# A change to a kernel

A Trainium2 kernel in raw Bass. Each change is traced through the code before it is run; then its result is given, and at the end why.

## The inputs

From the reference program:

~~~python
kernel_name = 'mk_recurrent_d2_jaxref_r8_6eb784'
~~~

The reference program's inputs, by name, type and shape:

~~~text
L0_attn_x: float32 [4, 256, 256]
L0_attn_W_qkv: float32 [768, 256]
L0_attn_W_out: float32 [256, 256]
L0_ffn_lut: float32 [16]
L0_ffn_gate_idx: int32 [688, 256]
L0_ffn_up_idx: int32 [688, 256]
L0_ffn_down_idx: int32 [256, 688]
L1_attn_Wq: float32 [256, 256]
L1_attn_Wk: float32 [256, 256]
L1_attn_Wv: float32 [256, 256]
L1_attn_Wo: float32 [256, 256]
L1_ffn_gate_w: float32 [64, 256]
L1_ffn_w_gate: float32 [64, 176, 256]
L1_ffn_w_up: float32 [64, 176, 256]
L1_ffn_w_down: float32 [64, 256, 176]
L1_ffn_sh_gate: float32 [352, 256]
L1_ffn_sh_up: float32 [352, 256]
L1_ffn_sh_down: float32 [256, 352]
~~~

## The kernel

This version passes the check below. Parts that the changes do not touch are left out, as marked.

~~~python
from contextlib import ExitStack
import concourse.bass as bass
from concourse import mybir
P = 128
F32 = mybir.dt.float32
BF16 = mybir.dt.bfloat16
I32 = mybir.dt.int32
U32 = mybir.dt.uint32
ALU = mybir.AluOpType
ACT = mybir.ActivationFunctionType
AX = mybir.AxisListType
B, S, D = 4, 256, 256
N = B * S
NT = N // P
DC = D // P
HALF = 512
NH = N // HALF
HEAD0 = 16
OUT0_SCALE = HEAD0 ** -0.5
ATT_EPS = 1e-9
LN_EPS = 1e-5
INTER = 688
LUT = 16
PIECES = 3
F_END = (P, 2 * P, 3 * P, 4 * P, INTER - P // 2, INTER)
FT = len(F_END)
QKV_ORDER = [2, 3, 0, 1, 4, 5]
HEAD1 = 8
E = 64
TOPK = 6
CAP = 2 * (-(-N * TOPK // E))
F = 176
FS = 352
FST = -(-FS // P)
ROW = D + 2
FA = 112
FC = F - FA
REST = CAP - P
PAIRS = E // 2
UNROLL = 4
TURNS = PAIRS // UNROLL
QUARTERS = 4
BY_PE = TOPK - 2
FAR = 65536.0
STRUCK = -2.0
def fsize(t):
    return F_END[t] - (F_END[t - 1] if t else 0)
def fstart(t):
    return F_END[t] - fsize(t)
def fssize(t):
    return min(P, FS - t * P)
def program(nc, x_d, wqkv_d, wout_d, lut_d, guidx_d, didx_d, wq_d, wk_d, wv_d, wo_d,
            gate_d, wgu_d, wda_d, wdc_d, shg_d, shu_d, shd_d, out_d, stage=2):
    ctx = ExitStack()
    with ctx:
        def sb(name, shape, dt=F32):
            return ctx.enter_context(nc.sbuf_tensor(name, shape, dt))
        def sem(name):
            return ctx.enter_context(nc.semaphore(name))
        ps = ctx.enter_context(nc.psum_tensor("ps", [P, 8, 512], F32))
# ... lines 61 to 65 left out
        R = sb("R", [P, 12900])
        gu_idx = R[:, 0:2752].bitcast(I32).rearrange("p (c o) -> p c o", c=DC)
        didx = R[:, 2752:4288].bitcast(I32).rearrange("p (f o) -> p f o", f=FT)
        onehot0 = R[:, 4288:5312].bitcast(BF16).rearrange("p (b n) -> p b n", b=2)
        bidx = R[:, 5312:6688].bitcast(BF16).rearrange("p (c o) -> p c o", c=DC)
        bdidx = R[:, 6688:7456].bitcast(BF16)
        dmask = R[:, 7456:9760].bitcast(BF16).rearrange("p (b n) -> p b n", b=3)
        diag = R[:, 9760:9760 + LUT * PIECES * P // 2].bitcast(BF16).rearrange("p (k i m) -> p k i m", k=LUT, i=PIECES)
        rows = R[:, 0:NT * TOPK * ROW].rearrange("p (t k r) -> p t k r", t=NT, k=TOPK)
        A = sb("A", [P, 9760])
        q_sb = A[:, 0:2048].rearrange("p (c n) -> p c n", c=DC)
# ... lines 77 to 89 left out
        H = sb("H", [P, 6144])
        wqkv = H[:, 0:1536].rearrange("p (c m) -> p c m", c=DC)
        h0 = H[:, :].rearrange("p (f n) -> p f n", f=FT)
# ... lines 93 to 96 left out
        W = sb("W", [P, 4288])
        wgu0 = W[:, 0:2752].rearrange("p (c o) -> p c o", c=DC)
        wd0 = W[:, 2752:4288].rearrange("p (f o) -> p f o", f=FT)
# ... lines 100 to 106 left out
        L = sb("L", [P, 4096])
        keep = L[:, 0:1024]
        silu0 = L[:, 1024:2048].rearrange("p (b n) -> p b n", b=2)
# ... lines 110 to 117 left out
        ring = sb("ring", [P, UNROLL, 2 * DC * 2 * F + 3 * D])
        rgu = [ring[:, u, 0:2 * DC * 2 * F].rearrange("p (e c m) -> p e c m", e=2, c=DC) for u in range(UNROLL)]
        rda = [ring[:, u, 1408:1920].rearrange("p (e d) -> p e d", e=2) for u in range(UNROLL)]
        rdc = [ring[:, u, 1920:2176] for u in range(UNROLL)]
        parts = R[:, 0:NT * TOPK * D].rearrange("p (t k d) -> p t k d", t=NT, k=TOPK)
        zeros = sb("zeros", [P, 2 * ROW])
        gatew = sb("gatew", [P, DC, E])
        before = sb("before", [P, P], BF16)
        ones = sb("ones", [P, P], BF16)
        ie = sb("ie", [P, E])
        first_slot = sb("first_slot", [P, E])
        token = sb("token", [P, NT, TOPK])
# ... lines 130 to 141 left out
        count = sb("count", [P, E])
# ... lines 143 to 146 left out
        lut = sb("lut", [P, LUT])
        lut_b = sb("lut_b", [P, PIECES, LUT], BF16)
        lut_p = sb("lut_p", [P, PIECES, LUT])
        lut_r = sb("lut_r", [P, 2, LUT])
        ident = sb("ident", [P, P])
        ident_b = sb("ident_b", [P, P], BF16)
        s_xin = [sem(f"s_xin{t}") for t in range(NT // 2)]
        s_wqkv = sem("s_wqkv")
        s_wout = sem("s_wout")
        s_lut = sem("s_lut")
        s_gidx = [sem(f"s_gidx{n}") for n in range(2)]
        s_didx = sem("s_didx")
        s_pool = sem("s_pool")
        s_ident = sem("s_ident")
        s_keep = sem("s_keep")
# ... lines 162 to 174 left out
        s_dec = sem("s_dec")
        s_bidx = sem("s_bidx")
        s_dmask = sem("s_dmask")
        s_diag = sem("s_diag")
        s_dused = sem("s_dused")
        s_wd = sem("s_wd")
        s_scan = sem("s_scan")
        s_prod = sem("s_prod")
        s_sg0 = sem("s_sg0")
        s_gu = sem("s_gu")
        s_up = sem("s_up")
        s_h = sem("s_h")
        s_d = sem("s_d")
        s_o = sem("s_o")
# ... lines 189 to 239 left out
        out_t = out_d.rearrange("b (t p) d -> p (b t) d", p=P)
        CUT = [(0, 4 * P), (4 * P, 8 * P), (8 * P, 2 * INTER)]
        GU = [(f, hf) for f in range(FT) for hf in range(NH)]
        WD_BANKS = FT * D // 512
        BETWEEN = [
            {8: (None,), 9: (None,), 10: (None,), 11: (None,), 12: (None,), 13: (None,), 14: (None,), 15: (None,)},
            {1: (None,), 2: (None,), 3: (None,), 4: (None,), 5: (None,), 6: (None,), 7: (None,), 8: (None,)},
            {},
        ]
        half = [slice(hf * HALF, (hf + 1) * HALF) for hf in range(NH)]
        TH = NT // NH
        JOBS = ([(kind, i) for hf in range(NH) for kind, i in [("qk", hf * TH + t) for t in range(TH)]
                 + [("v", c * NH + hf) for c in range(DC)]] + [("score", b) for b in range(B)]
                + [("vmix", b) for b in range(B)] + [("mixed", b) for b in range(B)] + [("shared", b) for b in range(B)])
        BY_DVE = ("vmix",)
        EARLY = TH + DC
        POSITIONS_BEFORE = {("qk", TH): 0, ("score", 0): 1}
        ROOT_BEFORE = ("v", 0)
        def bank_of(j):
            return j % 2 if j < EARLY else j % 4
        def bank_free(eng, j):
            earlier = [i for i in range(j) if bank_of(i) == bank_of(j)]
            if earlier:
                by_dve = JOBS[earlier[-1]][0] in BY_DVE
                n = sum((kind in BY_DVE) == by_dve for kind, _ in JOBS[:earlier[-1] + 1])
                eng.wait_ge(s_fd if by_dve else s_fa, n)
        GU1 = [(f, hf) for f in range(FST) for hf in range(NH)]
        slots = nc.dram_tensor("slots", (E * CAP, ROW), F32, kind="Internal").ap()
        parts_d = nc.dram_tensor("parts", (TOPK * N, D), F32, kind="Internal").ap()
        slots_p = slots.rearrange("(q e s) r -> q e s r", e=2, s=CAP)
        parts_t = parts_d.rearrange("(k t p) d -> p t k d", p=P, k=TOPK)
        SCAT = NT * TOPK
        block = ctx.enter_context(nc.Block())
        def turns(eng, body):
            with eng.Fori(0, TURNS - 1) as i:
                body(i * UNROLL, i, False)
            body((TURNS - 1) * UNROLL, TURNS - 1, True)
        def up_of(f, j):
            m = fsize(f)
            return ps[0:m, 2 * (j % 2) + 1] if f < FT - 1 else ps[m:2 * m, 2 * (j % 2)]
        def slots_in(e, n):
            return ps[:, e].rearrange("p (c n) -> p c n", c=DC)[:, :, 0:n]
        def full_of(eng, pair):
            both = eng.value_load(kinds[P - 1:P, bass.ds(pair, 1)], min_val=0, max_val=3)
            return both > 1, eng.snap(both % 2, min_val=0, max_val=1) > 0
        def full_number(eng, pair, e):
            return eng.value_load(sizes[P - 1:P, bass.ds(2 * pair + e, 1)], min_val=0, max_val=PAIRS)
        def by_size(eng, full, step):
            with eng.If(full):
                step(P, REST)
            with eng.Else():
                step(P, 0)
        def linker(eng, s):
            n = [0]
            def link(ins):
                n[0] += 1
                ins.then_inc(s, 1)
                eng.wait_ge(s, n[0])
            return link
        @block.sync
        def _(sp):
            for t in range(0, NT, 2):
                sp.dma_start(x_sb[:, t:t + 2], x_t[:, t:t + 2]).then_inc(s_xin[t // 2], 16)
            guidx_c = guidx_d.rearrange("(c p) o -> p c o", p=P)
            sp.dma_start(gu_idx[:, :, 0:CUT[0][1]], guidx_c[:, :, 0:CUT[0][1]]).then_inc(s_gidx[0], 16)
            sp.dma_start(wqkv, wqkv_d.rearrange("(c p) m -> p c m", p=P)).then_inc(s_wqkv, 16)
            sp.dma_start(gu_idx[:, :, CUT[0][1]:], guidx_c[:, :, CUT[0][1]:]).then_inc(s_gidx[1], 16)
            sp.dma_start(didx[:, 0:FT - 2],
                         didx_d[0:(FT - 2) * P].rearrange("(f p) o -> p f o", p=P)).then_inc(s_didx, 16)
            sp.wait_ge(s_pad, 1)
            for f in (FT - 2, FT - 1):
                sp.dma_start(didx[0:fsize(f), f], didx_d[fstart(f):F_END[f]]).then_inc(s_didx, 16)
            sp.dma_start(wout[:], wout_d.rearrange("(c p) m -> p c m", p=P)).then_inc(s_wout, 16)
            if stage == 0:
                sp.wait_ge(s_x1, NT // 2)
# ... lines 315 to 318 left out
            RP = E * CAP // P
            sp.dma_start(slots.rearrange("(p a b) r -> p a (b r)", p=P, b=2),
                         zeros[:].unsqueeze(1).broadcast_to((P, RP // 2, 2 * ROW))).then_inc(s_fill, 16)
            PR = TOPK * N // P
# ... lines 323 to 325 left out
            def load_weights(q, u):
                sp.dma_start(rgu[u], wgu_d[q]).then_inc(s_we[u], 16)
                sp.dma_start(rda[u][0:FA], wda_d[q]).then_inc(s_we[u], 16)
                sp.dma_start(rdc[u], wdc_d[q]).then_inc(s_we[u], 16)
            def load_slots(q, b, full):
                for e in range(2):
                    def load(first, rest):
                        sp.dma_start(xe[0:first, b, e, 0], slots_p[q, e, 0:first]).then_inc(s_xe[b], 16)
                        if rest:
                            sp.dma_start(xe[0:rest, b, e, 1], slots_p[q, e, P:CAP]).then_inc(s_xe[b], 16)
                        else:
                            sp.sem_inc(s_xe[b], 16)
                    by_size(sp, full[e], load)
            for u in range(UNROLL):
                load_weights(u, u)
            sp.wait_ge(s_gu, len(GU))
            sp.dma_start(wqk[:, :, 0:D], wq_d.rearrange("(c p) m -> p c m", p=P)).then_inc(s_w1a, 16)
            sp.dma_start(wqk[:, :, D:2 * D], wk_d.rearrange("(c p) m -> p c m", p=P)).then_inc(s_w1a, 16)
# ... lines 344 to 353 left out
            for b in range(UNROLL):
                load_slots(b, b, first_full if b == 0 else full_of(sp, b))
            def body(q, turn, last):
                for u in range(UNROLL):
                    if not last:
                        sp.wait_ge(s_te, 2 * q + (2 * u + 2))
                        sp.wait_ge(s_meta, 2 * q + (2 * u + 2))
                        load_slots(q + (u + UNROLL), u, full_of(sp, q + (u + UNROLL)))
                        sp.wait_ge(s_de, 2 * q + (2 * u + 2))
                        load_weights(q + (u + UNROLL), u)
# ... lines 364 to 366 left out
            for t in range(NT):
                sp.dma_start(parts[:, t], parts_t[:, t]).then_inc(s_part[t], 16)
            for i in range(QUARTERS):
                sp.wait_ge(s_res, i + 1)
# ... lines 371 to 373 left out
        def _(pool):
            link = linker(pool, s_pool)
            link(pool.memset(ident[:], 0.0))
            pool.affine_select(out=ident[:], in_=ident[:], compare_op=ALU.not_equal, fill=1.0, base=0,
                               pattern=[[-1, P]], channel_multiplier=1).then_inc(s_ident, 1)
            pool.wait_ge(s_ident, 1)
            pool.memset(didx[:, FT - 2:], 0).then_inc(s_pad, 1)
            pool.wait_ge(s_pad, 1)
            link(pool.memset(h0[fsize(FT - 1):, FT - 1], 0.0))
            link(pool.memset(keep, 1.0))
            pool.memset(keep.rearrange("p (b s) -> p b s", b=B)[:, :, 0:1], 0.0).then_inc(s_keep, 1)
            if stage:
# ... lines 386 to 390 left out
                pool.iota(ie[:], pattern=[[1, E]], base=0, channel_multiplier=0, allow_small_or_imprecise_dtypes=True)
                pool.iota(first_slot[:], pattern=[[CAP, E]], base=0, channel_multiplier=0,
                          allow_small_or_imprecise_dtypes=True)
                pool.iota(token[:], pattern=[[P, NT], [N, TOPK]], base=-int(FAR), channel_multiplier=1,
                          allow_small_or_imprecise_dtypes=True).then_inc(s_cst1, 1)
            link(pool.tensor_copy(ident_b[:], ident[:]))
            pool.wait_ge(s_lut, 16)
            left = lut[:]
            for i in range(PIECES):
# ... lines 400 to 404 left out
            for k in range(LUT):
                for i in range(PIECES):
                    ins = pool.tensor_scalar(diag[:, k, i], ident_b[:], lut_p[:, i, k:k + 1], None, ALU.mult)
                ins.then_inc(s_diag, 1)
            for j, (f, hf) in enumerate(GU):
                m = fsize(f)
                h = h0[0:m, f, half[hf]]
                pool.wait_ge(s_up, j + 1)
                pool.tensor_tensor(h, h, silu0[0:m, j % 2], ALU.mult).then_inc(s_h, 1)
            for hf in range(NH):
                for c in range(DC):
                    pool.wait_ge(s_scan, c + 1)
                    q = q_sb[:, c, half[hf]]
                    pool.tensor_tensor(k_sb[:, c, half[hf]], k_sb[:, c, half[hf]], q, ALU.mult)
                    pool.tensor_tensor(kv_sb[:, c, half[hf]], kv_sb[:, c, half[hf]], q, ALU.mult).then_inc(s_prod, 1)
            for i in range(NT // 2):
                pool.wait_ge(s_sg0, i + 1)
                x_i = x_sb[:, 2 * i:2 * i + 2]
                pool.tensor_tensor(x_i, x_i, gate0[:, 2 * i:2 * i + 2], ALU.add).then_inc(s_x1, 1)
            if not stage:
                return
# ... lines 426 to 437 left out
            def put(e, pair, u):
                def rows_of(first, rest):
                    pool.wait_ge(s_ya, 2 * pair + (e + 3))
                    for j, m, s in ((0, first, s_add[u][e]), (1, rest, s_more[u][e])):
                        if m:
                            pool.sem_inc(s_go)
                            pool.indirect_dma_start(
                                out=parts_d, in_=ye[0:m, u, e, j],
                                out_offset=bass.IndirectOffsetOnAxis(ap=target[0:m, u, e, j:j + 1], axis=0),
                                in_offset=None, bounds_check=TOPK * N - 1, oob_is_err=False
                            ).then_inc(s, 16)
                by_size(pool, full_number(pool, pair, e) > 0, rows_of)
            def landed(pair, b, n):
                for e in range(2):
                    def wait(first, rest):
                        pool.wait_ge(s_add[b][e], 16 * n)
                        pool.sem_inc(s_go)
                        if rest:
                            pool.wait_ge(s_more[b][e], 16 * number)
                            pool.sem_inc(s_go)
                    number = full_number(pool, pair, e)
                    by_size(pool, number > 0, wait)
                pool.sem_inc(s_added)
            def body(q, turn, last):
                for u in range(UNROLL):
                    for e in range(2):
                        put(e, q + u, u)
                    if u >= 2:
                        landed(q + (u - 2), u - 2, turn + 1)
                for u in (UNROLL - 2, UNROLL - 1):
                    landed(q + u, u, turn + 1)
# ... lines 469 to 471 left out
        def _(act):
            act.dma_start(lut[:], lut_d.rearrange("(a l) -> a l", a=1).broadcast_to((P, LUT))).then_inc(s_lut, 16)
            act.wait_ge(s_stat, 1)
            act.activation(rstd[:], rstd[:], ACT.Sqrt).then_inc(s_root, 1)
            for hf in range(NH):
                act.wait_ge(s_tr, TH * (hf + 1))
                act.copy(xT[:, 1, half[hf]], ps[:, 2 * hf + 1]).then_inc(s_xTb, 1)
            for lo, hi in CUT[1:]:
                act.wait_ge(s_gidx[1], 16)
                act.copy(bidx[:, :, lo:hi], gu_idx[:, :, lo:hi]).then_inc(s_bidx, 1)
            act.wait_ge(s_didx, 48)
            act.copy(bdidx, didx.rearrange("p f o -> p (f o)")).then_inc(s_bidx, 1)
            for i in range(2 * DC * NH):
                c, hf = i // NH % DC, i % NH
                relu, exp = ((k_sb, kv_sb), (q_sb, qe_sb))[i // (DC * NH)]
                act.wait_ge(s_qkv, i + 1)
                act.activation(exp[:, c, half[hf]], ps[:, 4 + i % 4], ACT.Relu, scale=-1.0).then_inc(s_neg, 1)
                act.wait_ge(s_neg, i + 1)
                act.activation(exp[:, c, half[hf]], exp[:, c, half[hf]], ACT.Exp, scale=-1.0)
                act.activation(relu[:, c, half[hf]], ps[:, 4 + i % 4], ACT.Relu).then_inc(s_e, 1)
            act.wait_ge(s_dused, LUT)
            act.copy(wd0.rearrange("p f o -> p (f o)"), ps[:, 0:WD_BANKS].rearrange("p b n -> p (b n)")).then_inc(s_wd, 1)
            for j, (f, hf) in enumerate(GU):
                m = fsize(f)
                act.wait_ge(s_gu, j + 1)
                if j >= 2:
                    act.wait_ge(s_h, j - 1)
                act.activation(silu0[0:m, j % 2], ps[0:m, 2 * (j % 2)], ACT.Silu)
                act.copy(h0[0:m, f, half[hf]], up_of(f, j)).then_inc(s_up, 1)
            def root(hf):
                ts = slice(hf * TH, (hf + 1) * TH)
                act.wait_ge(s_stat, hf + 2)
                act.activation(rstd[:, ts], rstd[:, ts], ACT.Sqrt).then_inc(s_root, 1)
            for i in range(NT // 2):
# ... lines 506 to 508 left out
                act.activation(gate0[:, 2 * i:2 * i + 2].rearrange("p t d -> p (t d)"), ps[:, 4 + i],
                               ACT.Silu).then_inc(s_g, 1)
            if not stage:
                return
            def take_xT1(hf):
                act.wait_ge(s_tr, NT + TH * (hf + 1))
                act.copy(xT[:, 1, half[hf]], ps[:, 2 * hf + 1]).then_inc(s_xTb, 1)
                if hf == 1:
                    act.copy(xT[:, 0, half[hf]], ps[:, 2 * hf]).then_inc(s_xTa, 1)
            def exponents(hf):
                act.wait_ge(s_sub, hf + 1)
                v = scores[:, hf * TH:(hf + 1) * TH]
                act.activation(v, v, ACT.Exp).then_inc(s_exp, 1)
            take_xT1(0)
            exponents(0)
            def take(j, out):
                act.wait_ge(s_job, j + 1)
                act.copy(out, ps[:, bank_of(j)]).then_inc(s_fa, 1)
            def take_slots(b, n, full):
                def take(first, rest):
                    act.wait_ge(s_te, n)
                    act.copy(xeT[:, b, 0, :, 0:first + rest], slots_in(0, first + rest)).then_inc(s_te0, 1)
                by_size(act, full, take)
            for j, (kind, n) in enumerate(JOBS):
# ... lines 533 to 561 left out
            def body(q, turn, last):
                full = full_of(act, q)
                for u in range(UNROLL):
# ... lines 565 to 568 left out
                        def silus(first, rest):
                            n = first + rest
                            act.wait_ge(s_gue, 2 * q + (2 * u + e + 1))
                            gates = ps[0:FA, 2 + 2 * e, 0:2 * CAP].rearrange("p (j n) -> p j n", j=2)
                            act.activation(sg[0:FA, b, e, :, 0:n], gates[:, :, 0:n], ACT.Silu).then_inc(s_se, 1)
# ... lines 574 to 576 left out
                    for e in range(2):
                        def weigh(first, rest):
                            act.wait_ge(s_de, 2 * q + (2 * u + e + 1))
                            act.wait_ge(s_added, q + (u + 1))
                            for j, m in ((0, first), (1, rest)):
                                if m:
                                    ins = act.activation(ye[0:m, u, e, j], ps[0:m, 6 + e, j * D:(j + 1) * D], ACT.Copy,
                                                         scale=weight[0:m, u, e, j:j + 1])
                            ins.then_inc(s_ya, 1)
                        by_size(act, full[e], weigh)
                    full = next_full
            act.sem_inc(s_ya, 2)
            turns(act, body)
            for i in range(QUARTERS):
                act.wait_ge(s_fin, i + 1)
                v = shared[:, 2 * i:2 * i + 2]
                act.activation(v, v, ACT.Silu).then_inc(s_gate1, 1)
        @block.tensor
        def _(pe):
            def transposes(xn, ready, tiles):
                for t in tiles:
                    pe.wait_ge(ready, t + 1)
                    for c in range(DC):
                        mm = pe.transpose(ps[:, 2 * (t // TH) + c, (t % TH) * P:(t % TH + 1) * P],
                                          xn(t)[:, c * P:(c + 1) * P], ident[:])
                    mm.then_inc(s_tr, 1)
# ... lines 603 to 615 left out
            for k in range(LUT):
                pe.wait_ge(s_dmask, k + 1)
                pe.wait_ge(s_diag, k + 1)
                for i in range(PIECES):
                    for n in range(WD_BANKS):
                        mm = pe.matmul(ps[:, n], diag[:, k, i], dmask[:, k % 3, n * 512:(n + 1) * 512],
                                       start=k == 0 and i == 0, stop=k == LUT - 1 and i == PIECES - 1)
                mm.then_inc(s_dused, 1)
            pe.wait_ge(s_wd, 1)
            for j, (f, hf) in enumerate(GU):
                m, lo = fsize(f), 2 * fstart(f)
                pe.wait_ge(s_dec, f // 2 + 1)
                if j >= 2:
                    pe.wait_ge(s_up, j - 1)
                for first, last, bank in ((0, m, 0), (m, 2 * m, 1)) if f < FT - 1 else ((0, 2 * m, 0),):
                    for c in range(DC):
                        mm = pe.matmul(ps[0:last - first, 2 * (j % 2) + bank], wgu0[:, c, lo + first:lo + last],
                                       xT[:, c, half[hf]], start=c == 0, stop=c == DC - 1)
                mm.then_inc(s_gu, 1)
            def logits(hf):
                tiles = range(hf * TH, (hf + 1) * TH)
                pe.wait_ge(s_gatew, 16)
                pe.wait_ge(s_xTa, NH + hf + 1)
                pe.wait_ge(s_xTb, NH + hf + 1)
                for t in tiles:
                    for c in range(DC):
                        mm = pe.matmul(ps[:, 4 + 2 * hf, t % TH * E:(t % TH + 1) * E], xT[:, c, t * P:(t + 1) * P],
                                       gatew[:, c], start=c == 0, stop=c == DC - 1)
                mm.then_inc(s_log, 1)
            def downs(tiles):
                for t in tiles:
                    for f in range(FT):
                        m = fsize(f) if f < FT - 1 else P
                        mm = pe.matmul(ps[:, 4 + t // 2, t % 2 * D:(t % 2 + 1) * D], h0[0:m, f, t * P:(t + 1) * P],
                                       wd0[0:m, f], start=f == 0, stop=f == FT - 1)
                    if t % 2:
                        mm.then_inc(s_d, 1)
            def outs(hf):
                pe.wait_ge(s_att, DC * (hf + 1))
                for t in range(hf * TH, (hf + 1) * TH):
                    for c in range(DC):
                        mm = pe.matmul(ps[:, t // 2, t % 2 * D:(t % 2 + 1) * D], kv_sb[:, c, t * P:(t + 1) * P],
                                       wout[:, c], start=c == 0, stop=c == DC - 1)
                    if t % 2:
                        mm.then_inc(s_o, 1)
            pe.wait_ge(s_kv, DC * NH)
            pe.wait_ge(s_wout, 16)
            pe.wait_ge(s_h, len(GU) - 1)
            downs(range(TH))
            pe.wait_ge(s_h, len(GU))
            downs(range(TH, TH + 2))
            outs(0)
# ... lines 668 to 673 left out
            def positions(hf):
                out = ps[:, 5 + 2 * hf, 0:TH * E]
                first, end = hf * TH, (hf + 1) * TH
                pe.wait_ge(s_mask, hf + 1)
                pe.matmul(out, before[:], chosen[:, first:end].rearrange("p t e -> p (t e)"), start=True, stop=False)
                for t in range(end - 1):
                    after = max(t + 1, first)
                    mm = pe.matmul(out[:, (after - first) * E:], ones[:],
                                   chosen[:, t:t + 1].broadcast_to((P, end - after, E)), start=False, stop=t == end - 2)
                mm.then_inc(s_pos, 1)
# ... lines 684 to 686 left out
            def transpose_slots(u, e, uses, full):
                def transpose(first, rest):
                    for j, m in ((0, first), (1, rest)):
                        if m:
                            for c in range(DC):
                                lo = (2 * c + j) * P
                                mm = pe.transpose(ps[:, e, lo:lo + P], xe[:, u, e, j, c * P:(c + 1) * P], ident[:])
                    mm.then_inc(s_te, 1)
                if e == 0:
                    pe.wait_ge(s_xe[u], 64 * uses)
                by_size(pe, full, transpose)
# ... lines 698 to 768 left out
                        def gate_up(first, rest):
                            n = first + rest
                            pe.wait_ge((s_te0, s_te1)[e], q + (u + 1))
                            for out, lo, m, s in ((ps[0:FA, 2 + 2 * e, 0:n], 0, FA, None),
                                                  (ps[:, 2 + 2 * e, CAP:CAP + n], 2 * FA, 2 * FC, s_gue),
                                                  (ps[0:FA, 3 + 2 * e, 0:n], FA, FA, s_ue)):
                                for c in range(DC):
                                    mm = pe.matmul(out, rgu[u][:, e, c, lo:lo + m], xeT[:, b, e, c, 0:n],
                                                   start=c == 0, stop=c == DC - 1)
                                if s is not None:
                                    mm.then_inc(s, 1)
# ... lines 780 to 785 left out
                        def down(first, rest):
                            if e == 0:
                                pe.wait_ge(s_ya, 2 * q + (2 * u + 2))
                            pe.wait_ge(s_he, 2 * q + (2 * u + e + 1))
                            for j, m in ((0, first), (1, rest)):
                                if m:
                                    out, slot = ps[0:m, 6 + e, j * D:(j + 1) * D], slice(j * P, j * P + m)
                                    pe.matmul(out, ha[0:FA, b, e, slot], rda[u][0:FA, e], start=True, stop=False)
                                    mm = pe.matmul(out, hc[:, b, e, slot], rdc[u], start=False, stop=True)
                            mm.then_inc(s_de, 1)
# ... lines 796 to 804 left out
        def _(dve):
            link = linker(dve, s_dve)
            def moments(ready, tiles):
                ts = slice(tiles[0], tiles[-1] + 1)
                for t in tiles:
                    ready(t)
                    ins = dve.bn_stats(stats[:, t], x_sb[:, t])
                link(ins)
                for t in tiles:
                    ins = dve.bn_aggr(mv[:, t], stats[:, t])
                link(ins)
                dve.tensor_scalar(rstd[:, ts], mv[:, ts, 1], LN_EPS, None, ALU.add).then_inc(s_stat, 1)
            def normalise(roots, tiles, out, done):
                ts = slice(tiles[0], tiles[-1] + 1)
                dve.wait_ge(s_root, roots)
                link(dve.reciprocal(rstd[:, ts], rstd[:, ts]))
                for t in tiles:
                    dve.tensor_scalar(out(t), x_sb[:, t], mv[:, t, 0:1], rstd[:, t:t + 1],
                                      ALU.subtract, ALU.mult).then_inc(done, 1)
            def take_xT(layer, hf):
                dve.wait_ge(s_tr, layer * NT + TH * (hf + 1))
                dve.tensor_copy(xT[:, 0, half[hf]], ps[:, 2 * hf]).then_inc(s_xTa, 1)
            moments(lambda t: dve.wait_ge(s_xin[t // 2], 16), range(NT))
            normalise(1, range(NT), lambda t: xn0[:, t], s_xn)
            for hf in range(NH):
                take_xT(0, hf)
            masks = iter(range(LUT))
            def mask_down():
                k = next(masks)
                if k == 0:
                    dve.wait_ge(s_bidx, 3)
                if k >= 3:
                    dve.wait_ge(s_dused, k - 2)
                dve.tensor_scalar(dmask[:, k % 3], bdidx, float(k), None, ALU.is_equal).then_inc(s_dmask, 1)
            def look_up(n, between):
                lo, hi = CUT[n]
                w = hi - lo
                idx, acc = (v[:, :, lo:hi] for v in (bidx, wgu0))
                def mask(k):
                    return onehot0[:, k % 2, 0:DC * w].rearrange("p (c o) -> p c o", c=DC)
                if n == 0:
                    link(dve.tensor_copy(idx, gu_idx[:, :, lo:hi]))
                else:
                    dve.wait_ge(s_bidx, n)
                    dve.wait_ge(s_dec, n)
                dve.tensor_scalar(acc, idx, 0.0, lut[:, 0:1], ALU.is_equal, ALU.mult)
                link(dve.tensor_scalar(mask(1), idx, 1.0, None, ALU.is_equal))
                for k in range(1, LUT):
                    if k + 1 < LUT:
                        dve.tensor_scalar(mask(k + 1), idx, float(k + 1), None, ALU.is_equal)
                    ins = dve.scalar_tensor_tensor(acc, mask(k), lut[:, k:k + 1], acc, ALU.mult, ALU.add)
                    if k < LUT - 1:
                        link(ins)
                    else:
                        ins.then_inc(s_dec, 1)
                    for _ in between.get(k, ()):
                        mask_down()
            dve.wait_ge(s_lut, 16)
            dve.wait_ge(s_gidx[0], 16)
            for n, between in enumerate(BETWEEN):
                look_up(n, between)
            def phi(relu, exp, c):
                link(dve.tensor_scalar(exp[:, c], exp[:, c], 1.0, -1.0, ALU.min, ALU.add))
                return dve.scalar_tensor_tensor(relu[:, c], exp[:, c], 1.0, relu[:, c], ALU.add, ALU.add)
            def times_k(c):
                for hf in range(NH):
                    i = 2 * DC * NH + c * NH + hf
                    dve.wait_ge(s_qkv, i + 1)
                    dve.tensor_tensor(kv_sb[:, c, half[hf]], ps[:, 4 + i % 4], k_sb[:, c, half[hf]],
                                      ALU.mult).then_inc(s_kv, 1)
            dve.wait_ge(s_e, 2 * DC * NH)
            dve.wait_ge(s_keep, 1)
            link(phi(k_sb, kv_sb, 0))
            times_k(0)
            link(phi(k_sb, kv_sb, 1))
            times_k(1)
            for c in range(DC):
                dve.wait_ge(s_kv, (c + 1) * NH)
                dve.tensor_tensor_scan(k_sb[:, c], keep, k_sb[:, c], 0.0, ALU.mult, ALU.add)
                dve.tensor_tensor_scan(kv_sb[:, c], keep, kv_sb[:, c], 0.0, ALU.mult, ALU.add)
                phi(q_sb, qe_sb, c).then_inc(s_scan, 1)
            def quotient(hf, c):
                v, w = k_sb[:, c, half[hf]], kv_sb[:, c, half[hf]]
                dve.wait_ge(s_prod, hf * DC + c + 1)
                link(dve.tensor_scalar(v, v, ATT_EPS, None, ALU.add))
                link(dve.reciprocal(v, v))
                dve.tensor_tensor(w, w, v, ALU.mult).then_inc(s_att, 1)
            def gated(i):
                gate = gate0[:, 2 * i:2 * i + 2].rearrange("p t d -> p (t d)")
                dve.wait_ge(s_g, i + 1)
                dve.wait_ge(s_o, i + 1)
                dve.scalar_tensor_tensor(gate, ps[:, i], OUT0_SCALE, gate, ALU.mult, ALU.mult).then_inc(s_sg0, 1)
            tiles_of = [range(hf * TH, (hf + 1) * TH) for hf in range(NH)]
            def x1_ready(t):
                dve.wait_ge(s_x1, t // 2 + 1)
            def row_of(t):
                return rows[:, t, 0, 0:D]
# ... lines 902 to 914 left out
            def logits_of(hf):
                return ps[:, 4 + 2 * hf, 0:TH * E].rearrange("p (t e) -> p t e", t=TH)
            def subtract_peak(hf):
                ts = slice(hf * TH, (hf + 1) * TH)
                dve.wait_ge(s_log, hf + 1)
                link(dve.tensor_reduce(peak[:, ts], logits_of(hf), AX.X, ALU.max))
                dve.tensor_tensor(scores[:, ts], logits_of(hf), peak[:, ts].unsqueeze(2).broadcast_to((P, TH, E)),
                                  ALU.subtract).then_inc(s_sub, 1)
# ... lines 923 to 937 left out
            def locate(hf):
                ts = slice(hf * TH, (hf + 1) * TH)
                for t in tiles_of[hf]:
                    ins = dve.max_index(top_i[:, t], top[:, t], scores[:, t])
                link(ins)
                link(dve.tensor_copy(top_f[:, ts], top_i[:, ts, 0:TOPK]))
                link(dve.tensor_tensor(onehot[:, ts].rearrange("p t k e -> p (t k) e"),
                                       ie[:].unsqueeze(1).broadcast_to((P, TH * TOPK, E)),
                                       top_f[:, ts].rearrange("p t k -> p (t k)").unsqueeze(2)
                                       .broadcast_to((P, TH * TOPK, E)), ALU.is_equal))
            def fill_rows(hf):
                ts = slice(hf * TH, (hf + 1) * TH)
                link(dve.tensor_reduce(total[:, ts], top[:, ts, 0:TOPK], AX.X, ALU.add))
                link(dve.tensor_scalar(total[:, ts], total[:, ts], 1e-20, None, ALU.add))
                link(dve.reciprocal(total[:, ts], total[:, ts]))
                dve.tensor_tensor(rows[:, ts, :, D + 1], top[:, ts, 0:TOPK],
                                  total[:, ts].unsqueeze(2).broadcast_to((P, TH, TOPK)), ALU.mult)
                dve.tensor_copy(rows[:, ts, :, D], token[:, ts])
# ... lines 956 to 1049 left out
                        def inners(first, rest):
                            n = first + rest
                            dve.wait_ge(s_se, 2 * q + (2 * u + e + 1))
                            dve.tensor_tensor(hc[e * FC:(e + 1) * FC, b, e, 0:n], ps[FC:2 * FC, 2 + 2 * e, CAP:CAP + n],
                                              sg[0:FC, b, e, 1, 0:n], ALU.mult)
                            dve.wait_ge(s_ue, 2 * q + (2 * u + e + 1))
                            dve.tensor_tensor(ha[0:FA, b, e, 0:n], ps[0:FA, 3 + 2 * e, 0:n], sg[0:FA, b, e, 0, 0:n],
                                              ALU.mult).then_inc(s_he, 1)
# ... lines 1058 to 1064 left out
            def finish(i):
                ts = quarter[i]
                dve.wait_ge(s_gate1, i + 1)
                link(dve.tensor_tensor(parts[:, ts, 0], shared[:, ts], mixed[:, ts], ALU.mult))
                dve.tensor_tensor(x_sb[:, ts], x_sb[:, ts], parts[:, ts, 0], ALU.add).then_inc(s_res, 1)
# ... lines 1070 to 1079 left out
def kernel(**inputs):
# ... lines 1081 to 1083 left out
    def T(name):
        return np.asarray(inputs[name]).swapaxes(-1, -2)
    PR, CH = PAIRS, DC
# ... lines 1087 to 1102 left out
    args = [nc.dram_tensor(f"in_{n}", a.shape, mybir.dt.from_np(a.dtype), kind="ExternalInput").ap()
            for n, a in arrays.items()]
    out = nc.dram_tensor("out", (B, S, D), F32, kind="ExternalOutput").ap()
# ... lines 1106 to 1108 left out
STAGE = 1
~~~

## The check

Each version is built for the chip and then run in the instruction-level simulator with its race detector on. The run must end, and the outputs must be finite and agree with the reference within bounds. A version can fail by a data race, a semaphore race, a deadlock, NaN or inf, wrong values, a read of memory that it has not written, or a refusal by the build. The simulator fills memory that was never written with NaN and refuses most reads of bytes that still belong to an earlier tile.

## Change 1, to the kernel above

~~~diff
--- before.py
+++ after.py
@@ -1,3 +1,5 @@
+import functools
+import itertools
 from contextlib import ExitStack
 import concourse.bass as bass
 from concourse import mybir
@@ -6,6 +8,7 @@
 BF16 = mybir.dt.bfloat16
 I32 = mybir.dt.int32
 U32 = mybir.dt.uint32
+U8 = mybir.dt.uint8
 ALU = mybir.AluOpType
 ACT = mybir.ActivationFunctionType
 AX = mybir.AxisListType
@@ -24,6 +27,9 @@
 PIECES = 3
 F_END = (P, 2 * P, 3 * P, 4 * P, INTER - P // 2, INTER)
 FT = len(F_END)
+BITS = 4
+TREE_OPS = 19
+DMASKS = 3
 QKV_ORDER = [2, 3, 0, 1, 4, 5]
 HEAD1 = 8
 E = 64
@@ -66,11 +72,9 @@
         R = sb("R", [P, 12900])
         gu_idx = R[:, 0:2752].bitcast(I32).rearrange("p (c o) -> p c o", c=DC)
         didx = R[:, 2752:4288].bitcast(I32).rearrange("p (f o) -> p f o", f=FT)
-        onehot0 = R[:, 4288:5312].bitcast(BF16).rearrange("p (b n) -> p b n", b=2)
-        bidx = R[:, 5312:6688].bitcast(BF16).rearrange("p (c o) -> p c o", c=DC)
-        bdidx = R[:, 6688:7456].bitcast(BF16)
-        dmask = R[:, 7456:9760].bitcast(BF16).rearrange("p (b n) -> p b n", b=3)
-        diag = R[:, 9760:9760 + LUT * PIECES * P // 2].bitcast(BF16).rearrange("p (k i m) -> p k i m", k=LUT, i=PIECES)
+        bdidx = R[:, 4288:4800].bitcast(BF16)
+        dmask = R[:, 4800:4800 + DMASKS * 512].bitcast(BF16).rearrange("p (b n) -> p b n", b=DMASKS)
+        diag = R[:, 6336:6336 + LUT * PIECES * P // 2].bitcast(BF16).rearrange("p (k i m) -> p k i m", k=LUT, i=PIECES)
         rows = R[:, 0:NT * TOPK * ROW].rearrange("p (t k r) -> p t k r", t=NT, k=TOPK)
         A = sb("A", [P, 9760])
         q_sb = A[:, 0:2048].rearrange("p (c n) -> p c n", c=DC)
@@ -120,6 +124,7 @@
         rda = [ring[:, u, 1408:1920].rearrange("p (e d) -> p e d", e=2) for u in range(UNROLL)]
         rdc = [ring[:, u, 1920:2176] for u in range(UNROLL)]
         parts = R[:, 0:NT * TOPK * D].rearrange("p (t k d) -> p t k d", t=NT, k=TOPK)
+        scratch = ring[:, :, :].rearrange("p u m -> p (u m)")[:, 0:8 * 8 * P].rearrange("p (b n) -> p b n", b=8)
         zeros = sb("zeros", [P, 2 * ROW])
         gatew = sb("gatew", [P, DC, E])
         before = sb("before", [P, P], BF16)
@@ -147,6 +152,7 @@
         lut = sb("lut", [P, LUT])
         lut_b = sb("lut_b", [P, PIECES, LUT], BF16)
         lut_p = sb("lut_p", [P, PIECES, LUT])
+        lut_x = sb("lut_x", [P, LUT // 2], U32)
         lut_r = sb("lut_r", [P, 2, LUT])
         ident = sb("ident", [P, P])
         ident_b = sb("ident_b", [P, P], BF16)
@@ -155,6 +161,7 @@
         s_wout = sem("s_wout")
         s_lut = sem("s_lut")
         s_gidx = [sem(f"s_gidx{n}") for n in range(2)]
+        s_tree = sem("s_tree")
         s_didx = sem("s_didx")
         s_pool = sem("s_pool")
         s_ident = sem("s_ident")
@@ -182,7 +189,7 @@
         s_prod = sem("s_prod")
         s_sg0 = sem("s_sg0")
         s_gu = sem("s_gu")
-        s_up = sem("s_up")
+        s_sg = sem("s_sg")
         s_h = sem("s_h")
         s_d = sem("s_d")
         s_o = sem("s_o")
@@ -240,12 +247,8 @@
         out_t = out_d.rearrange("b (t p) d -> p (b t) d", p=P)
         CUT = [(0, 4 * P), (4 * P, 8 * P), (8 * P, 2 * INTER)]
         GU = [(f, hf) for f in range(FT) for hf in range(NH)]
-        WD_BANKS = FT * D // 512
-        BETWEEN = [
-            {8: (None,), 9: (None,), 10: (None,), 11: (None,), 12: (None,), 13: (None,), 14: (None,), 15: (None,)},
-            {1: (None,), 2: (None,), 3: (None,), 4: (None,), 5: (None,), 6: (None,), 7: (None,), 8: (None,)},
-            {},
-        ]
+        WD_BANKS = 2
+        WD_F = WD_BANKS * 512 // D
         half = [slice(hf * HALF, (hf + 1) * HALF) for hf in range(NH)]
         TH = NT // NH
         JOBS = ([(kind, i) for hf in range(NH) for kind, i in [("qk", hf * TH + t) for t in range(TH)]
@@ -267,7 +270,7 @@
         slots = nc.dram_tensor("slots", (E * CAP, ROW), F32, kind="Internal").ap()
         parts_d = nc.dram_tensor("parts", (TOPK * N, D), F32, kind="Internal").ap()
         slots_p = slots.rearrange("(q e s) r -> q e s r", e=2, s=CAP)
-        parts_t = parts_d.rearrange("(k t p) d -> p t k d", p=P, k=TOPK)
+        parts_t = parts_d.rearrange("(t p k) d -> p t k d", p=P, k=TOPK)
         SCAT = NT * TOPK
         block = ctx.enter_context(nc.Block())
         def turns(eng, body):
@@ -303,9 +306,9 @@
             guidx_c = guidx_d.rearrange("(c p) o -> p c o", p=P)
             sp.dma_start(gu_idx[:, :, 0:CUT[0][1]], guidx_c[:, :, 0:CUT[0][1]]).then_inc(s_gidx[0], 16)
             sp.dma_start(wqkv, wqkv_d.rearrange("(c p) m -> p c m", p=P)).then_inc(s_wqkv, 16)
-            sp.dma_start(gu_idx[:, :, CUT[0][1]:], guidx_c[:, :, CUT[0][1]:]).then_inc(s_gidx[1], 16)
             sp.dma_start(didx[:, 0:FT - 2],
                          didx_d[0:(FT - 2) * P].rearrange("(f p) o -> p f o", p=P)).then_inc(s_didx, 16)
+            sp.dma_start(gu_idx[:, :, CUT[0][1]:], guidx_c[:, :, CUT[0][1]:]).then_inc(s_gidx[1], 16)
             sp.wait_ge(s_pad, 1)
             for f in (FT - 2, FT - 1):
                 sp.dma_start(didx[0:fsize(f), f], didx_d[fstart(f):F_END[f]]).then_inc(s_didx, 16)
@@ -336,6 +339,7 @@
                         else:
                             sp.sem_inc(s_xe[b], 16)
                     by_size(sp, full[e], load)
+            sp.wait_ge(s_dec, len(CUT) + 1)
             for u in range(UNROLL):
                 load_weights(u, u)
             sp.wait_ge(s_gu, len(GU))
@@ -391,7 +395,7 @@
                 pool.iota(ie[:], pattern=[[1, E]], base=0, channel_multiplier=0, allow_small_or_imprecise_dtypes=True)
                 pool.iota(first_slot[:], pattern=[[CAP, E]], base=0, channel_multiplier=0,
                           allow_small_or_imprecise_dtypes=True)
-                pool.iota(token[:], pattern=[[P, NT], [N, TOPK]], base=-int(FAR), channel_multiplier=1,
+                pool.iota(token[:], pattern=[[P * TOPK, NT], [1, TOPK]], base=-int(FAR), channel_multiplier=TOPK,
                           allow_small_or_imprecise_dtypes=True).then_inc(s_cst1, 1)
             link(pool.tensor_copy(ident_b[:], ident[:]))
             pool.wait_ge(s_lut, 16)
@@ -406,11 +410,6 @@
                 for i in range(PIECES):
                     ins = pool.tensor_scalar(diag[:, k, i], ident_b[:], lut_p[:, i, k:k + 1], None, ALU.mult)
                 ins.then_inc(s_diag, 1)
-            for j, (f, hf) in enumerate(GU):
-                m = fsize(f)
-                h = h0[0:m, f, half[hf]]
-                pool.wait_ge(s_up, j + 1)
-                pool.tensor_tensor(h, h, silu0[0:m, j % 2], ALU.mult).then_inc(s_h, 1)
             for hf in range(NH):
                 for c in range(DC):
                     pool.wait_ge(s_scan, c + 1)
@@ -476,11 +475,8 @@
             for hf in range(NH):
                 act.wait_ge(s_tr, TH * (hf + 1))
                 act.copy(xT[:, 1, half[hf]], ps[:, 2 * hf + 1]).then_inc(s_xTb, 1)
-            for lo, hi in CUT[1:]:
-                act.wait_ge(s_gidx[1], 16)
-                act.copy(bidx[:, :, lo:hi], gu_idx[:, :, lo:hi]).then_inc(s_bidx, 1)
-            act.wait_ge(s_didx, 48)
-            act.copy(bdidx, didx.rearrange("p f o -> p (f o)")).then_inc(s_bidx, 1)
+            act.wait_ge(s_didx, 16)
+            act.copy(bdidx, didx[:, 0:WD_F].rearrange("p f o -> p (f o)")).then_inc(s_bidx, 1)
             for i in range(2 * DC * NH):
                 c, hf = i // NH % DC, i % NH
                 relu, exp = ((k_sb, kv_sb), (q_sb, qe_sb))[i // (DC * NH)]
@@ -490,14 +486,13 @@
                 act.activation(exp[:, c, half[hf]], exp[:, c, half[hf]], ACT.Exp, scale=-1.0)
                 act.activation(relu[:, c, half[hf]], ps[:, 4 + i % 4], ACT.Relu).then_inc(s_e, 1)
             act.wait_ge(s_dused, LUT)
-            act.copy(wd0.rearrange("p f o -> p (f o)"), ps[:, 0:WD_BANKS].rearrange("p b n -> p (b n)")).then_inc(s_wd, 1)
+            act.copy(wd0[:, 0:WD_F].rearrange("p f o -> p (f o)"), ps[:, 0:WD_BANKS].rearrange("p b n -> p (b n)")).then_inc(s_wd, 1)
             for j, (f, hf) in enumerate(GU):
                 m = fsize(f)
                 act.wait_ge(s_gu, j + 1)
                 if j >= 2:
                     act.wait_ge(s_h, j - 1)
-                act.activation(silu0[0:m, j % 2], ps[0:m, 2 * (j % 2)], ACT.Silu)
-                act.copy(h0[0:m, f, half[hf]], up_of(f, j)).then_inc(s_up, 1)
+                act.activation(silu0[0:m, j % 2], ps[0:m, 2 * (j % 2)], ACT.Silu).then_inc(s_sg, 1)
             def root(hf):
                 ts = slice(hf * TH, (hf + 1) * TH)
                 act.wait_ge(s_stat, hf + 2)
@@ -618,7 +613,7 @@
                 pe.wait_ge(s_diag, k + 1)
                 for i in range(PIECES):
                     for n in range(WD_BANKS):
-                        mm = pe.matmul(ps[:, n], diag[:, k, i], dmask[:, k % 3, n * 512:(n + 1) * 512],
+                        mm = pe.matmul(ps[:, n], diag[:, k, i], dmask[:, k % DMASKS, n * 512:(n + 1) * 512],
                                        start=k == 0 and i == 0, stop=k == LUT - 1 and i == PIECES - 1)
                 mm.then_inc(s_dused, 1)
             pe.wait_ge(s_wd, 1)
@@ -626,7 +621,7 @@
                 m, lo = fsize(f), 2 * fstart(f)
                 pe.wait_ge(s_dec, f // 2 + 1)
                 if j >= 2:
-                    pe.wait_ge(s_up, j - 1)
+                    pe.wait_ge(s_h, j - 1)
                 for first, last, bank in ((0, m, 0), (m, 2 * m, 1)) if f < FT - 1 else ((0, 2 * m, 0),):
                     for c in range(DC):
                         mm = pe.matmul(ps[0:last - first, 2 * (j % 2) + bank], wgu0[:, c, lo + first:lo + last],
@@ -660,6 +655,7 @@
                         mm.then_inc(s_o, 1)
             pe.wait_ge(s_kv, DC * NH)
             pe.wait_ge(s_wout, 16)
+            pe.wait_ge(s_dec, len(CUT) + 1)
             pe.wait_ge(s_h, len(GU) - 1)
             downs(range(TH))
             pe.wait_ge(s_h, len(GU))
@@ -828,41 +824,75 @@
             normalise(1, range(NT), lambda t: xn0[:, t], s_xn)
             for hf in range(NH):
                 take_xT(0, hf)
+            def inner(j):
+                f, hf = GU[j]
+                m = fsize(f)
+                dve.wait_ge(s_sg, j + 1)
+                dve.tensor_tensor(h0[0:m, f, half[hf]], up_of(f, j), silu0[0:m, j % 2], ALU.mult).then_inc(s_h, 1)
             masks = iter(range(LUT))
             def mask_down():
                 k = next(masks)
                 if k == 0:
-                    dve.wait_ge(s_bidx, 3)
-                if k >= 3:
-                    dve.wait_ge(s_dused, k - 2)
-                dve.tensor_scalar(dmask[:, k % 3], bdidx, float(k), None, ALU.is_equal).then_inc(s_dmask, 1)
-            def look_up(n, between):
+                    dve.wait_ge(s_bidx, 1)
+                if k >= DMASKS:
+                    dve.wait_ge(s_dused, k - DMASKS + 1)
+                dve.tensor_scalar(dmask[:, k % DMASKS], bdidx, float(k), None, ALU.is_equal).then_inc(s_dmask, 1)
+            trees = [0]
+            trees = itertools.count()
+            def look_up(idx, out, between):
+                a, w = idx.shape[1], idx.shape[2]
+                base = TREE_OPS * next(trees)
+                def buf(b):
+                    return scratch[:, b, 0:a * w].rearrange("p (a n) -> p a n", a=a)
+                def byte(b):
+                    return scratch[:, b, 0:a * w].bitcast(U8)[:, 0:4 * a * w:4].rearrange("p (a n) -> p a n", a=a)
+                low, bit = buf(4).bitcast(U32), [None, byte(5), byte(6), byte(7)]
+                value = [out] + [buf(b) for b in range(4)]
+                bits = idx.bitcast(U32)
+                step = itertools.count(1)
+                def done(ins, last=False):
+                    ins.then_inc(s_dec if last else s_tree, 1)
+                    for job in between.get(next(step), ()):
+                        job()
+                def leaf(b, i):
+                    done(dve.tensor_scalar(value[b].bitcast(U32), low, lut_x[:, i:i + 1],
+                                           lut[:, 2 * i:2 * i + 1].bitcast(U32), ALU.bitwise_and, ALU.bitwise_xor))
+                def merge(b, i, c, ready, last=False):
+                    dve.wait_ge(s_tree, base + ready)
+                    done(dve.copy_predicated(value[b], bit[i], value[c]), last)
+                done(dve.tensor_scalar(low, bits, 31, 31, ALU.logical_shift_left, ALU.arith_shift_right))
+                for b in range(1, BITS):
+                    done(dve.tensor_scalar(buf(4 + b).bitcast(U32), bits, 1 << b, None, ALU.bitwise_and))
+                dve.wait_ge(s_tree, base + 1)
+                leaf(0, 0)
+                leaf(1, 1)
+                leaf(2, 2)
+                merge(0, 1, 1, 6)
+                leaf(3, 3)
+                leaf(1, 4)
+                merge(2, 1, 3, 9)
+                leaf(4, 5)
+                merge(0, 2, 2, 11)
+                leaf(2, 6)
+                merge(1, 1, 4, 12)
+                leaf(3, 7)
+                merge(2, 1, 3, 16)
+                merge(1, 2, 2, 17)
+                merge(0, 3, 1, 18, last=True)
+            dve.wait_ge(s_lut, 16)
+            dve.tensor_tensor(lut_x[:], lut[:, 0:LUT:2].bitcast(U32), lut[:, 1:LUT:2].bitcast(U32), ALU.bitwise_xor)
+            def cut(n):
                 lo, hi = CUT[n]
-                w = hi - lo
-                idx, acc = (v[:, :, lo:hi] for v in (bidx, wgu0))
-                def mask(k):
-                    return onehot0[:, k % 2, 0:DC * w].rearrange("p (c o) -> p c o", c=DC)
-                if n == 0:
-                    link(dve.tensor_copy(idx, gu_idx[:, :, lo:hi]))
-                else:
-                    dve.wait_ge(s_bidx, n)
-                    dve.wait_ge(s_dec, n)
-                dve.tensor_scalar(acc, idx, 0.0, lut[:, 0:1], ALU.is_equal, ALU.mult)
-                link(dve.tensor_scalar(mask(1), idx, 1.0, None, ALU.is_equal))
-                for k in range(1, LUT):
-                    if k + 1 < LUT:
-                        dve.tensor_scalar(mask(k + 1), idx, float(k + 1), None, ALU.is_equal)
-                    ins = dve.scalar_tensor_tensor(acc, mask(k), lut[:, k:k + 1], acc, ALU.mult, ALU.add)
-                    if k < LUT - 1:
-                        link(ins)
-                    else:
-                        ins.then_inc(s_dec, 1)
-                    for _ in between.get(k, ()):
-                        mask_down()
-            dve.wait_ge(s_lut, 16)
+                return gu_idx[:, :, lo:hi], wgu0[:, :, lo:hi]
+            def inner_at(*places):
+                return {p: (functools.partial(inner, j),) for p, j in places}
             dve.wait_ge(s_gidx[0], 16)
-            for n, between in enumerate(BETWEEN):
-                look_up(n, between)
+            look_up(*cut(0), {n: (mask_down,) for n in (13, 15, 17)})
+            dve.wait_ge(s_gidx[1], 16)
+            look_up(*cut(1), {n: (mask_down,) for n in range(4, 17)})
+            look_up(*cut(2), inner_at((9, 0), (15, 1)))
+            dve.wait_ge(s_didx, 48)
+            look_up(didx[:, WD_F:], wd0[:, WD_F:], inner_at((2, 2), (9, 3), (16, 4)))
             def phi(relu, exp, c):
                 link(dve.tensor_scalar(exp[:, c], exp[:, c], 1.0, -1.0, ALU.min, ALU.add))
                 return dve.scalar_tensor_tensor(relu[:, c], exp[:, c], 1.0, relu[:, c], ALU.add, ALU.add)
@@ -874,15 +904,20 @@
                                       ALU.mult).then_inc(s_kv, 1)
             dve.wait_ge(s_e, 2 * DC * NH)
             dve.wait_ge(s_keep, 1)
+            inner(5)
             link(phi(k_sb, kv_sb, 0))
             times_k(0)
+            inner(6)
             link(phi(k_sb, kv_sb, 1))
             times_k(1)
+            inner(7)
             for c in range(DC):
                 dve.wait_ge(s_kv, (c + 1) * NH)
                 dve.tensor_tensor_scan(k_sb[:, c], keep, k_sb[:, c], 0.0, ALU.mult, ALU.add)
                 dve.tensor_tensor_scan(kv_sb[:, c], keep, kv_sb[:, c], 0.0, ALU.mult, ALU.add)
+                inner(8 + 2 * c)
                 phi(q_sb, qe_sb, c).then_inc(s_scan, 1)
+                inner(9 + 2 * c)
             def quotient(hf, c):
                 v, w = k_sb[:, c, half[hf]], kv_sb[:, c, half[hf]]
                 dve.wait_ge(s_prod, hf * DC + c + 1)
~~~

### Trace

1. Diff, in order.
- Imports, `U8`, `BITS`, `TREE_OPS = 19`, `DMASKS = 3`.
- `R`: `onehot0` and `bidx` go; `bdidx`, `dmask`, `diag` move.
- `scratch` is a view over `ring`; `lut_x` [P,8] U32 is new.
- Semaphores: `s_tree` new, `s_sg` replaces `s_up`.
- `WD_BANKS` 3 -> 2, `WD_F` new; `BETWEEN` goes.
- `parts_t` and the `token` iota change from k-major to token-major rows.
- SP: the second `gu_idx` load comes after the first `didx` load; weight loads wait on `s_dec`.
- Pool: its product loop over `GU` goes.
- ACT: `bdidx` copies four f blocks after `s_didx` 16; `wd0` copies two banks; silu increments `s_sg`.
- PE: banks wait on `s_h`; `downs` also waits on `s_dec` 4.
- DVE: `inner`, a select tree in `look_up`, four calls of it, and `inner(5)` to `inner(11)` later.

2. Layout of `R`. `WD_F` = 2*512/256 = 4, so `bdidx` needs 1024 bf16 = 512 words, 4288:4800. `dmask` takes 3*512 words to 6336. `diag` takes 16*3*64 = 3072 words to 9408. All lie inside 12900 and apart from `didx`, which ends at 4288.

3. Does `scratch` fit? One `ring` slot is 1408+768 = 2176 words, four give 8704; the view needs 8*1024 = 8192. Cut 0 and cut 1 use 2*512 = 1024 words per buffer, cut 2 uses 2*352 = 704, the down part 2*256 = 512. The new line `sp.wait_ge(s_dec, len(CUT) + 1)` holds the ring loads until all four trees end.

4. `token` is 6*(128t+p)+k-65536 and `parts_t` reads row (t*128+p)*6+k. The two maps agree; the largest row is 6143, within `TOPK * N`.

5. The ACT wait `act.wait_ge(s_didx, 16)` precedes a read of `didx[:, 0:4]`. Three DMAs add 16 each to `s_didx`: that block, then f = 4 and f = 5 after `s_pad`. `s_pad` comes from Pool's memset and does not order the first DMA. The Trainium skill's DMA page says completion is not FIFO per issuing engine and that DMAs sharing a semaphore can fill each other's count. So 16 can be reached by mixed increments. This is a possible fault, dependent on when the later loads finish; it stays open for ranking.

6. Pool's removed loop carried `s_h`, which used to cover Pool's memset of `h0[64:, 5]`. PE still reads those partitions in `downs`. The memset is linked before the `diag` work, and PE waits `s_diag` up to 16 before the GU matmuls, so the memset remains ordered.

7. Banks of GU: job j uses bank 2*(j%2) and, for f < 5, the next one. PE at j >= 2 waits `s_h` j-1, thus `inner(j-2)` is complete, and that one waited for `s_sg` j-1. Both readers of the banks are finished. For f = 5 the product reads ps[64:128] and `silu0[0:64]`: one PSUM input and one SBUF input, legal, and the same form as `inners`. `silu0` reuse is closed by ACT's `s_h` j-1.

8. Masks: steps 13, 15, 17 of cut 0 give three, and steps 4..16 of cut 1 give thirteen, 16 in total. Mask 3 waits `s_dused` 1, for slot 0. Mask 15 waits 13, so matmul set 12 has released slot 0. The rotation is sound.

9. `lut_x` is written without an increment, then read by `leaf(0, 0)` after a wait on the later `low` instruction. The DVE queue is strict FIFO and each tree's first wait is behind that later completion; the kernel's older `acc` chain had this shape. Operand types: the leaf has two `[P,1]` scalars, both U32. The predicate view takes byte 0 of each word, where 2, 4 or 8 appears as nonzero. The arithmetic shift on a U32 view is meant to spread bit 0 over the word; how an unsigned dtype treats it, the Trainium skill does not say.

10. Count of the tree, by steps: 1 `low`; 2,3,4 bits; 5,6,7 leaves 0,1,2; 8 merge(ready 6); 9 leaf 3; 10 leaf 4; 11 merge(9); 12 leaf 5; 13 merge(11); 14 leaf 6; 15 merge(12); 16 leaf 7; 17 merge(16); 18 merge(17); 19 merge(18, last). Selection: value 0 gets entries 0..7 by step 13, value 1 gets 8..15 by step 18, and bit 3 picks between them. The data flow is right.

11. Which semaphore do the 19 steps raise? `ins.then_inc(s_dec if last else s_tree, 1)`: step 19 raises only `s_dec`. A tree therefore adds 18 to `s_tree`, whereas `base = TREE_OPS * next(trees)` advances by 19. Does another line add the missing one? `s_tree` is new in this diff, and no other added line increments it; `mask_down` and `inner` raise `s_dmask` and `s_h`.

12. First tree, base 0: step 17 waits 16 with 16 raised, step 18 waits 17 with 17, step 19 waits 18 with 18. All are met; `s_tree` ends at 18 and `s_dec` at 1.

13. Second tree, base 19. After steps 1..4 `s_tree` can reach 22, and the wait for 20 passes. Step 8 waits 25 with 18+7 = 25 raised. Step 11 waits 28 with 28. Step 13 waits 30 with 30. Step 15 waits 31 with 32. Step 17 waits 19+16 = 35, but steps 1..16 raise `s_tree` only to 18+16 = 34. The next increment is step 17 itself, behind the wait on the same queue. DVE stops there for ever.

14. Consequences: `s_dec` stays at 1, so SP waits for 4. All sixteen masks were issued at steps 4..16, so PE goes on to the GU jobs, but job 2 needs `s_h` 1 from `inner(0)` in the third tree, which DVE never reaches. ACT then starves too. Nothing frees DVE.

15. Ranking. The wait for 35 against 34 is certain on every schedule. The shared `s_didx` count is a possible race, reached earlier in time and flagged only if the detector treats the three loads as unordered. The forecast is a deadlock on DVE in the second `look_up`, with a semaphore race on `s_didx` as the lesser alternative.

Verdict before the run: it deadlocks (chance of passing: 2 in 100).

### Result

The version failed with a semaphore race.

~~~text
SemaphoreRace: Activation (I-1814) waits for semaphore $110 s_didx >= 16, which can be met by SP (I-58) (incremented it to 16) and also by SP (I-62) (incremented it to 48): on hardware the wait may pass after either.
~~~

## Trying a fix

Step 5 found this: Activation's `s_didx` wait for 16 can be met by I-58 or, at 48, by I-62, because three loads share the semaphore. The first needs its own. Steps 11 to 13 hold too: each tree raises `s_tree` by 18, so `TREE_OPS` must be 18.

~~~diff
--- before.py
+++ after.py
@@ -29,5 +29,5 @@
 FT = len(F_END)
 BITS = 4
-TREE_OPS = 19
+TREE_OPS = 18
 DMASKS = 3
 QKV_ORDER = [2, 3, 0, 1, 4, 5]
@@ -164,4 +164,5 @@
         s_tree = sem("s_tree")
         s_didx = sem("s_didx")
+        s_didx_head = sem("s_didx_head")
         s_pool = sem("s_pool")
         s_ident = sem("s_ident")
@@ -308,5 +309,5 @@
             sp.dma_start(wqkv, wqkv_d.rearrange("(c p) m -> p c m", p=P)).then_inc(s_wqkv, 16)
             sp.dma_start(didx[:, 0:FT - 2],
-                         didx_d[0:(FT - 2) * P].rearrange("(f p) o -> p f o", p=P)).then_inc(s_didx, 16)
+                         didx_d[0:(FT - 2) * P].rearrange("(f p) o -> p f o", p=P)).then_inc(s_didx_head, 16)
             sp.dma_start(gu_idx[:, :, CUT[0][1]:], guidx_c[:, :, CUT[0][1]:]).then_inc(s_gidx[1], 16)
             sp.wait_ge(s_pad, 1)
@@ -476,5 +477,5 @@
                 act.wait_ge(s_tr, TH * (hf + 1))
                 act.copy(xT[:, 1, half[hf]], ps[:, 2 * hf + 1]).then_inc(s_xTb, 1)
-            act.wait_ge(s_didx, 16)
+            act.wait_ge(s_didx_head, 16)
             act.copy(bdidx, didx[:, 0:WD_F].rearrange("p f o -> p (f o)")).then_inc(s_bidx, 1)
             for i in range(2 * DC * NH):
@@ -892,5 +893,5 @@
             look_up(*cut(1), {n: (mask_down,) for n in range(4, 17)})
             look_up(*cut(2), inner_at((9, 0), (15, 1)))
-            dve.wait_ge(s_didx, 48)
+            dve.wait_ge(s_didx, 32)
             look_up(didx[:, WD_F:], wd0[:, WD_F:], inner_at((2, 2), (9, 3), (16, 4)))
             def phi(relu, exp, c):
~~~

Only the first load raises `s_didx_head`, so 16 means exactly that block. The last tree reads only the blocks of the other two loads, and 32 counts both. With a base step of 18, the second tree's step 17 waits for 34, which steps 1 to 16 supply. One more semaphore is needed. The main remaining risks are the arithmetic shift on a U32 view, which could give wrong values, and orderings that rest on left-out lines. Chance of passing: 72 in 100.

The patched version failed with a data race.

~~~text
RaceCondition: Single-core race (core 0)
WRITE(ring) without proper synchronization with prior op READ(ring) which is DVE instruction #37, but this WRITE is only synchronized with DVE instructions through #35.
Prior Instruction I-4332 : DVE CopyPredicated wait:S[s_tree]>=6 out=[dt.float32@W_set:[[4288, 128], [1376, 2], [1, 512]]] in=[dt.uint8@ring_set+20480:[[34816, 128], [4, 1024]], dt.float32@ring_set:[[8704, 128], [1, 1024]]]  update:S[s_tree]++1
[cut]
~~~

### A second try, on top of the first

The run shows that the shared count is gone; a further fault that it hid now appears. I-4332, DVE instruction #37, is `merge(0, 1, 1, 6)`, step 8 of the first tree: it reads `buf(0)` at the start of `ring`. The message is cut before the writer. By the code that is `leaf(1, 4)`, step 10, which overwrites `buf(0)`; its last wait covers step 6, DVE #35. A repair must make the overwrite wait for step 8. The same slip stands at `leaf(2, 6)`, which overwrites what step 13 read, after a wait for 11 only. `leaf(3, 7)` is covered already, by the wait for 11 at step 13. Across trees, step 19 reads `buf(0)` and `byte(7)`, which the next tree overwrites; it raises only `s_dec`, so each later tree must wait for the preceding trees' `s_dec`.

~~~diff
--- before.py
+++ after.py
@@ -843,5 +843,8 @@
             def look_up(idx, out, between):
                 a, w = idx.shape[1], idx.shape[2]
-                base = TREE_OPS * next(trees)
+                tree = next(trees)
+                base = TREE_OPS * tree
+                if tree:
+                    dve.wait_ge(s_dec, tree)
                 def buf(b):
                     return scratch[:, b, 0:a * w].rearrange("p (a n) -> p a n", a=a)
@@ -871,8 +874,10 @@
                 merge(0, 1, 1, 6)
                 leaf(3, 3)
+                dve.wait_ge(s_tree, base + 8)
                 leaf(1, 4)
                 merge(2, 1, 3, 9)
                 leaf(4, 5)
                 merge(0, 2, 2, 11)
+                dve.wait_ge(s_tree, base + 13)
                 leaf(2, 6)
                 merge(1, 1, 4, 12)
~~~

Every reuse of a scratch buffer now follows a wait for its last reader: steps 8 and 13 inside a tree, step 19 through `s_dec` between trees. Each added wait names a count already issued on the same queue, so none can deadlock. The other buffers and operands were already covered. What remains is the value of the arithmetic shift on a U32 view, the strided byte predicate, and any overlap made by left-out lines. Chance of passing: 74 in 100.

The patched version passed the check.

The run confirms the two repairs together: the separate count with `TREE_OPS = 18`, and the waits on scratch reuse. No hunk was tested alone, nor on a chip. The patch cures the fault. The try overstates "reads `buf(0)` and `byte(7)`": `dve.wait_ge(s_tree, base + 1)` already covered `buf(0)`. Only step 4's overwrite of `byte(7)` lacked a wait, so the `s_dec` wait before step 1 also holds steps 1 to 3 behind step 19, which is more than needed.

## Why change 1 failed

The rule for the first fault comes from the Trainium skill's DMA page: loads in flight that share a semaphore can fill each other's count, so a partial count identifies none of them. Before the change ACT waited for 48, the total of all three loads, which no mixture could reach early. A chip could be harmed: early engine completions of a tail load can fill the count while part of the first block is missing, and ACT would copy stale indices into `bdidx`. That harm was not run.

The second fault has its own rule, which the first try's run shows: the detector does not take DVE's queue order as enough for an overwrite of bytes that an earlier DVE instruction reads. A wait or an explicit drain has to cover that reader. In the chain before the change, `link` put such a wait before each reuse of the two mask buffers within a look-up, and `dve.wait_ge(s_dec, n)` did so between look-ups. That a chip would be harmed by the scratch reuse was not shown.

The trace in hindsight. Step 5 found the fault and cited the right rule, but called it "dependent on when the later loads finish". Step 15 then placed it below the deadlock as flagged "only if the detector treats the three loads as unordered". Nothing printed orders them, since no SP wait on `s_didx` lies between the loads. The ACT wait also comes ahead of ACT's `ACT.Exp` loop, while the deadlock lies late in DVE's second tree, and step 15 itself noted the earlier position.

The count in steps 11 to 13 holds, and the patched version uses 18. The deadlock itself was not run. Step 14 misplaces the masks: thirteen are issued at steps 4..16 of the second tree and three in the first, as step 8 had counted. Its conclusion is unaffected.

Step 10 said "The data flow is right" after checking values only, and the passing run bears that out for the values. It never asked when a scratch buffer may be rewritten. Step 9's ordering of `lut_x` holds, because a wait for the completion of the later `low` instruction stands before the read. The overwrites at steps 10 and 14 and the next tree's step 4 had only queue order behind their last readers, and no step of the trace looked at them.

To carry over. When a wait on a semaphore shared by several DMAs is lowered from their total to a partial count, check that every increment which the wait does not count is ordered after that wait, or after the increments that it does count; if one is ordered after neither, rank the semaphore race as certain under this checker and ahead of a deadlock met later. When a chain of operations reuses scratch buffers, also check for each overwrite that a wait or an explicit drain covers the last reader, even on the same engine.
